# Scan-input phase: a different PSUM bank for the x_dbl projection output, with the matching guard in the input projection

A Trainium2 kernel in raw Bass, reviewed for correctness before it was run.

## The reference

~~~python
import numpy as np
import jax
import jax.numpy as jnp
def _softmax(x, axis=-1):
    return jax.nn.softmax(x, axis=axis)
def _gelu(x):
    return jax.nn.gelu(x, approximate=True)
def _silu(x):
    return jax.nn.silu(x)
def _sigmoid(x):
    return jax.nn.sigmoid(x)
def _layernorm(x, axis=-1, eps=1e-05):
    m = jnp.mean(x, axis=axis, keepdims=True)
    v = jnp.var(x, axis=axis, keepdims=True)
    return (x - m) / jnp.sqrt(v + eps)
def _scatter_add(tgt, idx, src, axis=0):
    return tgt.at[idx].add(src)
def _segment_sum(src, seg, n):
    return jax.ops.segment_sum(src, seg, n)
kernel_name = 'mk_decoder_postln_d1_seqx_r4_af7456'
def setup_inputs(seed: int=0):
    np.random.seed(seed)
    _w = jnp.asarray
    def _rec_inputs():
        import jax
        import jax.numpy as jnp
        _rk = jax.random.key(seed)
        x = 2.818e-05 + 1 * jax.random.normal(jax.random.fold_in(_rk, 1), (4, 512, 512), jnp.float32)
        _lenS = 512 - jax.random.randint(jax.random.fold_in(_rk, 7), (4,), 0, max(1, 512 // 4) + 1, jnp.int32)
        _lenS2 = 512 - jax.random.randint(jax.random.fold_in(_rk, 8), (4,), 0, max(1, 512 // 4) + 1, jnp.int32)
        _ctx_1024P = jax.random.normal(jax.random.fold_in(_rk, 11), (4, 16, 256), jnp.float32)
        _ctx_1024c = jax.random.dirichlet(jax.random.fold_in(_rk, 511), 0.3 * jnp.ones((16,), jnp.float32), (4, 512))
        _ctx_1024t = jnp.einsum('bsk,bkd->bsd', _ctx_1024c, _ctx_1024P)
        _ctx_1024t = _ctx_1024t * jax.lax.rsqrt(jnp.mean(jnp.square(_ctx_1024t)) + 1e-12) * 0.953939
        ctx_1024 = 7.22013e-05 + 1.00017 * (_ctx_1024t + 0.3 * jax.random.normal(jax.random.fold_in(_rk, 611), (4, 512, 256), jnp.float32))
        return (x, ctx_1024)
    x, ctx_1024 = _rec_inputs()
    def _L0_attn_setup():
        import jax, jax.numpy as jnp
        import numpy as np
        import math
        H = 16
        KV = 8
        D = 128
        HID = 512
        LAYER_IDX = 1
        LAMBDA_INIT = 0.8 - 0.6 * math.exp(-0.3 * LAYER_IDX)
        EPS = 1e-05
        key = jax.random.key(seed)
        ks = jax.random.split(key, 8)
        B, S = (2, 512)
        op_size = H * D + 2 * KV * D
        return {'hidden_states': jax.random.normal(ks[0], (B, S, HID), jnp.float32), 'Wqkv_w': jax.random.normal(ks[1], (op_size, HID), jnp.float32) * 0.02, 'Wqkv_b': jnp.zeros((op_size,), jnp.float32), 'lambda_q1': jax.random.normal(ks[2], (D,), jnp.float32) * 0.1, 'lambda_k1': jax.random.normal(ks[3], (D,), jnp.float32) * 0.1, 'lambda_q2': jax.random.normal(ks[4], (D,), jnp.float32) * 0.1, 'lambda_k2': jax.random.normal(ks[5], (D,), jnp.float32) * 0.1, 'subln_w': jnp.ones((2 * D,), jnp.float32), 'out_w': jax.random.normal(ks[6], (HID, H * D), jnp.float32) * 0.02, 'out_b': jnp.zeros((HID,), jnp.float32)}
    _L0_attn_all = _L0_attn_setup()
    _L0_attn_in = {k: v for k, v in _L0_attn_all.items() if k in ('Wqkv_w', 'Wqkv_b', 'lambda_q1', 'lambda_k1', 'lambda_q2', 'lambda_k2', 'subln_w', 'out_w', 'out_b')}
    del _L0_attn_all
    def _L0_xattn_setup():
        import jax, jax.numpy as jnp
        import numpy as np
        B_, L_, D_MODEL = (4, 512, 256)
        D_STATE, D_CONV, EXPAND = (16, 4, 2)
        D_INNER = EXPAND * D_MODEL
        DT_RANK = (D_MODEL + 15) // 16
        def silu(x):
            return x * jax.nn.sigmoid(x)
        key = jax.random.key(seed)
        ks = jax.random.split(key, 10)
        f32 = jnp.float32
        hidden_states = jax.random.normal(ks[0], (B_, L_, D_MODEL), dtype=f32)
        z = jax.random.normal(ks[1], (B_, D_INNER, L_), dtype=f32)
        in_proj_w = jax.random.normal(ks[2], (D_INNER, D_MODEL), dtype=f32) * 0.02
        conv_w = jax.random.normal(ks[3], (D_INNER, 1, D_CONV), dtype=f32) * 0.1
        conv_b = jax.random.normal(ks[4], (D_INNER,), dtype=f32) * 0.02
        x_proj_w = jax.random.normal(ks[5], (DT_RANK + 2 * D_STATE, D_INNER), dtype=f32) * 0.02
        dt_proj_w = jax.random.uniform(ks[6], (D_INNER, DT_RANK), dtype=f32, minval=-DT_RANK ** (-0.5), maxval=DT_RANK ** (-0.5))
        dt = jnp.exp(jax.random.uniform(ks[7], (D_INNER,), dtype=f32, minval=np.log(0.001), maxval=np.log(0.1)))
        dt_proj_b = jnp.log(jnp.expm1(dt))
        A_log = jnp.log(jnp.broadcast_to(jnp.arange(1, D_STATE + 1, dtype=f32), (D_INNER, D_STATE)))
        D = jnp.ones((D_INNER,), f32)
        return {'hidden_states': hidden_states, 'z': z, 'in_proj_w': in_proj_w, 'conv_w': conv_w, 'conv_b': conv_b, 'x_proj_w': x_proj_w, 'dt_proj_w': dt_proj_w, 'dt_proj_b': dt_proj_b, 'A_log': A_log, 'D': D}
    _L0_xattn_all = _L0_xattn_setup()
    _L0_xattn_in = {k: v for k, v in _L0_xattn_all.items() if k in ('in_proj_w', 'conv_w', 'conv_b', 'x_proj_w', 'dt_proj_w', 'dt_proj_b', 'A_log', 'D')}
    del _L0_xattn_all
    def _L0_ffn_setup():
        import jax, jax.numpy as jnp
        import numpy as np
        B, S, EMB = (4, 512, 512)
        LAT, HID = (128, 256)
        E, K = (16, 8)
        SCALE = 2.5
        def _w(key, shape, fan_in):
            return jax.random.normal(key, shape, jnp.float32) * fan_in ** (-0.5)
        def _sqrelu(x):
            return jnp.square(jax.nn.relu(x))
        key = jax.random.key(seed)
        ks = jax.random.split(key, 11)
        return {'x': jax.random.normal(ks[0], (B, S, EMB), jnp.float32), 'sw1': _w(ks[1], (HID, EMB), EMB), 'swg': _w(ks[2], (HID, EMB), EMB), 'sw2': _w(ks[3], (EMB, HID), HID), 'rw1': _w(ks[4], (E, HID, LAT), LAT), 'rwg': _w(ks[5], (E, HID, LAT), LAT), 'rw2': _w(ks[6], (E, LAT, HID), HID), 'Wg': _w(ks[7], (E, EMB), EMB), 'Wdown': _w(ks[8], (LAT, EMB), EMB), 'Wup': _w(ks[9], (EMB, LAT), LAT), 'biases': jnp.zeros((E,), jnp.float32)}
    _L0_ffn_all = _L0_ffn_setup()
    _L0_ffn_in = {k: v for k, v in _L0_ffn_all.items() if k in ('sw1', 'swg', 'sw2', 'rw1', 'rwg', 'rw2', 'Wg', 'Wdown', 'Wup', 'biases')}
    del _L0_ffn_all
    return {'x': x, 'ctx_1024': ctx_1024, 'L0_attn_Wqkv_w': _L0_attn_in['Wqkv_w'], 'L0_attn_Wqkv_b': _L0_attn_in['Wqkv_b'], 'L0_attn_lambda_q1': _L0_attn_in['lambda_q1'], 'L0_attn_lambda_k1': _L0_attn_in['lambda_k1'], 'L0_attn_lambda_q2': _L0_attn_in['lambda_q2'], 'L0_attn_lambda_k2': _L0_attn_in['lambda_k2'], 'L0_attn_subln_w': _L0_attn_in['subln_w'], 'L0_attn_out_w': _L0_attn_in['out_w'], 'L0_attn_out_b': _L0_attn_in['out_b'], 'L0_xattn_in_proj_w': _L0_xattn_in['in_proj_w'], 'L0_xattn_conv_w': _L0_xattn_in['conv_w'], 'L0_xattn_conv_b': _L0_xattn_in['conv_b'], 'L0_xattn_x_proj_w': _L0_xattn_in['x_proj_w'], 'L0_xattn_dt_proj_w': _L0_xattn_in['dt_proj_w'], 'L0_xattn_dt_proj_b': _L0_xattn_in['dt_proj_b'], 'L0_xattn_A_log': _L0_xattn_in['A_log'], 'L0_xattn_D': _L0_xattn_in['D'], 'L0_ffn_sw1': _L0_ffn_in['sw1'], 'L0_ffn_swg': _L0_ffn_in['swg'], 'L0_ffn_sw2': _L0_ffn_in['sw2'], 'L0_ffn_rw1': _L0_ffn_in['rw1'], 'L0_ffn_rwg': _L0_ffn_in['rwg'], 'L0_ffn_rw2': _L0_ffn_in['rw2'], 'L0_ffn_Wg': _L0_ffn_in['Wg'], 'L0_ffn_Wdown': _L0_ffn_in['Wdown'], 'L0_ffn_Wup': _L0_ffn_in['Wup'], 'L0_ffn_biases': _L0_ffn_in['biases']}
def reference(x, ctx_1024, L0_attn_Wqkv_w, L0_attn_Wqkv_b, L0_attn_lambda_q1, L0_attn_lambda_k1, L0_attn_lambda_q2, L0_attn_lambda_k2, L0_attn_subln_w, L0_attn_out_w, L0_attn_out_b, L0_xattn_in_proj_w, L0_xattn_conv_w, L0_xattn_conv_b, L0_xattn_x_proj_w, L0_xattn_dt_proj_w, L0_xattn_dt_proj_b, L0_xattn_A_log, L0_xattn_D, L0_ffn_sw1, L0_ffn_swg, L0_ffn_sw2, L0_ffn_rw1, L0_ffn_rwg, L0_ffn_rw2, L0_ffn_Wg, L0_ffn_Wdown, L0_ffn_Wup, L0_ffn_biases):
    import jax
    import jax.numpy as jnp
    def _L0_attn_ref(hidden_states, Wqkv_w, Wqkv_b, lambda_q1, lambda_k1, lambda_q2, lambda_k2, subln_w, out_w, out_b):
        import jax, jax.numpy as jnp
        import numpy as np
        import math
        H = 16
        KV = 8
        D = 128
        HID = 512
        LAYER_IDX = 1
        LAMBDA_INIT = 0.8 - 0.6 * math.exp(-0.3 * LAYER_IDX)
        EPS = 1e-05
        B, S, _ = hidden_states.shape
        qkv = hidden_states @ Wqkv_w.T + Wqkv_b
        q, k, v = jnp.split(qkv, [H * D, H * D + KV * D], axis=-1)
        q = q.reshape(B, S, H // 2, 2, D)
        k = k.reshape(B, S, KV // 2, 2, D)
        v = v.reshape(B, S, KV // 2, 2 * D)
        rep = H // KV
        k = jnp.repeat(k, rep, axis=2)
        v = jnp.repeat(v, rep, axis=2)
        scale = D ** (-0.5)
        causal = jnp.tril(jnp.ones((S, S), bool))
        neg = jnp.finfo(jnp.float32).min
        def attn_map(qi, ki):
            s = jnp.einsum('bqhd,bkhd->bhqk', qi, ki) * scale
            s = jnp.where(causal, s, neg)
            return jax.nn.softmax(s, axis=-1)
        p1 = attn_map(q[:, :, :, 0], k[:, :, :, 0])
        p2 = attn_map(q[:, :, :, 1], k[:, :, :, 1])
        lam1 = jnp.exp(jnp.sum(lambda_q1 * lambda_k1))
        lam2 = jnp.exp(jnp.sum(lambda_q2 * lambda_k2))
        lam = lam1 - lam2 + LAMBDA_INIT
        p = p1 - lam * p2
        o = jnp.einsum('bhqk,bkhe->bqhe', p, v)
        rms = jax.lax.rsqrt(jnp.mean(o * o, axis=-1, keepdims=True) + EPS)
        o = o * rms * subln_w
        o = o * (1.0 - LAMBDA_INIT)
        o = o.reshape(B, S, H * D)
        return o @ out_w.T + out_b
    def _L0_xattn_ref(hidden_states, z, in_proj_w, conv_w, conv_b, x_proj_w, dt_proj_w, dt_proj_b, A_log, D):
        import jax, jax.numpy as jnp
        import numpy as np
        B_, L_, D_MODEL = (4, 512, 256)
        D_STATE, D_CONV, EXPAND = (16, 4, 2)
        D_INNER = EXPAND * D_MODEL
        DT_RANK = (D_MODEL + 15) // 16
        def silu(x):
            return x * jax.nn.sigmoid(x)
        Bsz, L, _ = hidden_states.shape
        d_inner, _, d_conv = conv_w.shape
        dt_rank = dt_proj_w.shape[1]
        d_state = A_log.shape[1]
        x = jnp.einsum('bld,ed->bel', hidden_states, in_proj_w)
        xc = jax.lax.conv_general_dilated(x, conv_w, window_strides=(1,), padding=[(d_conv - 1, 0)], feature_group_count=d_inner, dimension_numbers=('NCH', 'OIH', 'NCH'))
        x = silu(xc + conv_b[None, :, None])
        x_dbl = jnp.einsum('bdl,ed->bel', x, x_proj_w)
        dt_low, Bm, Cm = jnp.split(x_dbl, [dt_rank, dt_rank + d_state], axis=1)
        dt = jnp.einsum('brl,dr->bdl', dt_low, dt_proj_w)
        dt = jax.nn.softplus(dt + dt_proj_b[None, :, None])
        A = -jnp.exp(A_log)
        dt_t = jnp.moveaxis(dt, -1, 0)
        B_t = jnp.moveaxis(Bm, -1, 0)
        C_t = jnp.moveaxis(Cm, -1, 0)
        u_t = jnp.moveaxis(x, -1, 0)
        def step(state, inp):
            d, b, c, u = inp
            dA = jnp.exp(d[..., None] * A)
            state = state * dA + (d * u)[..., None] * b[:, None, :]
            y = jnp.einsum('bdn,bn->bd', state, c)
            return (state, y)
        state0 = jnp.zeros((Bsz, d_inner, d_state), x.dtype)
        _, ys = jax.lax.scan(step, state0, (dt_t, B_t, C_t, u_t))
        y = jnp.moveaxis(ys, 0, 2)
        y = y + D[None, :, None] * x
        y = y * silu(z)
        return jnp.swapaxes(y, 1, 2)
    def _L0_ffn_ref(x, sw1, swg, sw2, rw1, rwg, rw2, Wg, Wdown, Wup, biases):
        import jax, jax.numpy as jnp
        import numpy as np
        B, S, EMB = (4, 512, 512)
        LAT, HID = (128, 256)
        E, K = (16, 8)
        SCALE = 2.5
        def _w(key, shape, fan_in):
            return jax.random.normal(key, shape, jnp.float32) * fan_in ** (-0.5)
        def _sqrelu(x):
            return jnp.square(jax.nn.relu(x))
        b, s, d = x.shape
        x2 = x.reshape(-1, d)
        shared = x2 @ sw1.T * _sqrelu(x2 @ swg.T) @ sw2.T
        xl = x2 @ Wdown.T
        probas = jax.nn.sigmoid(x2 @ Wg.T)
        _, idx = jax.lax.top_k(probas + biases, K)
        p = jnp.take_along_axis(probas, idx, axis=-1)
        p = p / p.sum(-1, keepdims=True) * SCALE
        T = x2.shape[0]
        w_dense = jnp.zeros((T, E), x2.dtype).at[jnp.arange(T)[:, None], idx].add(p)
        acc = jnp.zeros_like(xl)
        for e in range(E):
            ye = xl @ rw1[e].T * _sqrelu(xl @ rwg[e].T) @ rw2[e].T
            acc = acc + w_dense[:, e:e + 1] * ye
        out = shared + acc @ Wup.T
        return out.reshape(b, s, d)
    x = _layernorm(x + _L0_attn_ref(x, L0_attn_Wqkv_w, L0_attn_Wqkv_b, L0_attn_lambda_q1, L0_attn_lambda_k1, L0_attn_lambda_q2, L0_attn_lambda_k2, L0_attn_subln_w, L0_attn_out_w, L0_attn_out_b), axis=-1)
    x = _layernorm(x + _L0_xattn_ref(ctx_1024, x, L0_xattn_in_proj_w, L0_xattn_conv_w, L0_xattn_conv_b, L0_xattn_x_proj_w, L0_xattn_dt_proj_w, L0_xattn_dt_proj_b, L0_xattn_A_log, L0_xattn_D), axis=-1)
    x = _layernorm(x + _L0_ffn_ref(x, L0_ffn_sw1, L0_ffn_swg, L0_ffn_sw2, L0_ffn_rw1, L0_ffn_rwg, L0_ffn_rw2, L0_ffn_Wg, L0_ffn_Wdown, L0_ffn_Wup, L0_ffn_biases), axis=-1)
    return x
_drawn_inputs = setup_inputs
def setup_inputs(seed=0):
    import zlib
    import numpy as np
    out = dict(_drawn_inputs(seed))
    spreads = {'L0_attn_Wqkv_b': (0.0, 0.1),
     'L0_attn_subln_w': (1.0, 0.2),
     'L0_attn_out_b': (0.0, 0.1),
     'L0_xattn_D': (1.0, 0.6),
     'L0_ffn_biases': (0.0, 0.1)}
    factors = {'L0_attn_lambda_q2': 3.225,
     'L0_xattn_x_proj_w': 8.0,
     'L0_xattn_dt_proj_w': 8.0,
     'L0_xattn_dt_proj_b': 8.0,
     'L0_xattn_A_log': 8.0}
    for name, (base, spread) in spreads.items():
        noise = np.random.default_rng([zlib.crc32(name.encode()), seed]).standard_normal(out[name].shape)
        drawn = base * np.exp(spread * noise) if base else spread * noise
        out[name] = jnp.asarray(drawn.astype(out[name].dtype))
    for name, factor in factors.items():
        out[name] = (out[name] * factor).astype(out[name].dtype)
    return out
~~~

## The kernel before

This version failed with a data race:

~~~text
PsumBankConflict: PSUM bank conflict (core 0): PE WRITE(psX) and the earlier Activation READ(psX) both use PSUM bank 3, partitions 0-31, and nothing orders them: the earlier instruction is Activation instruction #12 and engine PE is only synchronized with Activation instructions through #10. Two engines may not access one 2048-byte PSUM bank within the same 32-partition quadrant at the same time, reads included and whether or not their bytes overlap (here partitions 0-127 on Activation and 0-47 on PE): the bank is one single-ported RAM per partition and the hardware does not arbitrate. On trn2 the NEFF runs to completion and NRT reports TRAINIUM_NC_ERROR_TYPE_PSUM_COLLISION (NRT_EXEC_COMPLETED_WITH_ERR, code 1004), a colliding read can return corrupted data and a colliding Activation or DVE write is mostly dropped; measured for every pairing of a PE write, an Activation read or write and a DVE read or write in one block, clean across quadrants and across banks. Order the two with a semaphore wait, or put them on different banks. (neuron-cc's scheduler fences such pairs, in a pass concourse does not run; Tile serializes the accesses to each PSUM bank.)
Prior Instruction I-354 : ACT Activation wait:S[conv_step]>=16 out=[dt.float32@tanh_set+1536:[[2048, 128], [1, 512]]] in=[dt.float32@psX_set+1536:[[2048, 128], [1, 512]], 0, 1, 0] func=ActivationFunctionType.Tanh  update:S[tanh_done]++1
[cut]
~~~

Parts that the change does not touch are left out, as marked.

~~~python
import math
from contextlib import ExitStack
import concourse.bass as bass
from concourse import mybir
F32 = mybir.dt.float32
F32R = mybir.dt.float32r
BF16 = mybir.dt.bfloat16
ALU = mybir.AluOpType
ACT = mybir.ActivationFunctionType
AX = mybir.AxisListType
P = 128
B, T, HID = 4, 512, 512
KT = HID // P
TT = T // P
G = 4
HD = 128
E2 = 2 * HD
QC, KC, VC = 4 * HD, 2 * HD, E2
GC = QC + KC + VC
LAMBDA_INIT = 0.8 - 0.6 * math.exp(-0.3)
SCALE = HD ** -0.5
EPS = 1e-5
NEG = -1e30
CT = 4
NS = 16
RANK = 16
TAPS = 4
CTX = 256
NE = 16
LAT = 128
TOPK = 8
ROUTE_SCALE = 2.5
ATANH = (2.0000000078777487, 0.6666631593508026, 0.40024853723499904,
         0.27961418834331303, 0.2817465726538725)
WGT = 0
SW1 = WGT + KT * NE
SWG = SW1 + KT * 256
SW2 = SWG + KT * 256
WDN = SW2 + 2 * HID
WUP = WDN + KT * LAT
RW = WUP + HID
WCOLS = RW + NE * 768
def rsqrt_newton(dve, step, y, v, tmp):
    step(dve.scalar_tensor_tensor(tmp, y, -0.5, y, ALU.mult, ALU.mult))
    step(dve.tensor_tensor(tmp, tmp, v, ALU.mult))
    step(dve.scalar_tensor_tensor(y, tmp, 1.5, y, ALU.add, ALU.mult))
def chained(engine, sem):
    count = [0]
    def step(ins):
        count[0] += 1
        ins.then_inc(sem, 1)
        engine.wait_ge(sem, count[0])
    return step
def clear(nc, sems):
    nums = [s.num for s in sems]
    assert nums == list(range(nums[0], nums[0] + len(nums)))
    nc.vector.sem_clear(range(nums[0], nums[-1] + 1))
    nc.all_engine_barrier(sem_only=True)
def setup(nc, d, s):
    with ExitStack() as ctx:
        def sb(name, shape, dt=F32):
            return ctx.enter_context(nc.sbuf_tensor(name, shape, dt))
        lams = sb("lams", [P, 4, P])
        prod = sb("lam_prod", [P, 2, P])
        lsum = sb("lam_sum", [P, 2])
        lexp = sb("lam_exp", [P, 2])
        alog = sb("alog", [P, CT * NS])
        sems = [ctx.enter_context(nc.semaphore(n)) for n in
                ("loaded", "cleared", "const_done", "lam_step", "act_step")]
        loaded, cleared, const_done, lam_step, act_step = sems
        with nc.Block() as block:
            @block.sync
            def _(sp):
                for n in range(4):
                    sp.dma_start(lams[:, n, :], d["lam"][n:n + 1, :].broadcast_to([P, P])).then_inc(loaded, 16)
                sp.dma_start(alog[:, :], d["alog"]).then_inc(loaded, 16)
                sp.dma_start(s["Dcol"][:, :], d["Dcol"]).then_inc(loaded, 16)
            @block.gpsimd
            def _(pool):
                nc.gpsimd.memset(s["ident"][:, :], 0.0).then_inc(cleared, 1)
                nc.gpsimd.memset(s["identb"][:, :], 0.0).then_inc(cleared, 1)
                nc.gpsimd.memset(s["maskb"][:, :], 0.0).then_inc(cleared, 1)
                pool.wait_ge(cleared, 3)
                for m in ("ident", "identb"):
                    nc.gpsimd.affine_select(out=s[m][:, :], in_=s[m][:, :], compare_op=ALU.not_equal, fill=1.0,
                                            base=0, pattern=[[-1, P]], channel_multiplier=1).then_inc(const_done, 1)
                nc.gpsimd.affine_select(out=s["maskb"][:, :], in_=s["maskb"][:, :], compare_op=ALU.is_ge, fill=NEG,
                                        base=0, pattern=[[-1, P]], channel_multiplier=1).then_inc(const_done, 1)
                nc.gpsimd.memset(s["ones"][:, :], 1.0).then_inc(const_done, 1)
                nc.gpsimd.memset(s["two"][:, :], 2.0).then_inc(const_done, 1)
                pool.wait_ge(const_done, 5)
            @block.vector
            def _(dve):
                step = chained(dve, lam_step)
                dve.wait_ge(loaded, 96)
                for n in range(2):
                    step(nc.vector.tensor_tensor(prod[:, n, :], lams[:, 2 * n, :], lams[:, 2 * n + 1, :], ALU.mult))
                step(nc.vector.reduce_sum(lsum[:, :], prod[:, :, :], AX.X))
                dve.wait_ge(act_step, 2)
                step(nc.vector.tensor_tensor(s["neglam"][:, :], lexp[:, 1:2], lexp[:, 0:1], ALU.subtract))
                step(nc.vector.tensor_scalar(s["neglam"][:, :], s["neglam"][:, :], -LAMBDA_INIT, None, ALU.add))
                step(nc.vector.tensor_scalar(s["negA"][:, :], s["negA"][:, :], -1.0, None, ALU.mult))
            @block.scalar
            def _(act):
                act.wait_ge(loaded, 96)
                nc.scalar.activation(s["negA"][:, :], alog[:, :], ACT.Exp).then_inc(act_step, 1)
                act.wait_ge(lam_step, 3)
                nc.scalar.activation(lexp[:, :], lsum[:, :], ACT.Exp).then_inc(act_step, 1)
def scan_inputs(nc, d, s):
    with ExitStack() as ctx:
        def sb(name, shape, dt=F32):
            return ctx.enter_context(nc.sbuf_tensor(name, shape, dt))
        win = sb("win", [P, 2, CT * P])
        wxp = sb("wxp", [P, CT, RANK + 2 * NS])
        wdt = sb("wdt", [RANK, CT * P])
        cols = sb("scan_cols", [P, CT, TAPS + 2])
        ctxT = sb("ctxT", [P, 2, 2, T])
        xpad = sb("xpad", [P, CT, TAPS - 1 + T])
        th = sb("tanh", [P, CT, T])
        u = sb("u", [P, 2, CT, T])
        xdbl = sb("xdbl", [RANK + 2 * NS, T])
        v = sb("v", [P, CT, T])
        e = sb("e", [P, CT, T])
        z = sb("z", [P, CT, T])
        z2 = sb("z2", [P, CT, T])
        dt = sb("dt", [P, CT, T])
        dtu = sb("dtu", [P, CT, T])
        ud = sb("u_skip", [P, CT, T])
        xraw = sb("x_raw", [P, KT * T])
        xhi = sb("x_split_hi", [P, KT * T], F32R)
        xlo = sb("x_split_lo", [P, KT * T], F32R)
        psX = ctx.enter_context(nc.psum_tensor("psX", [P, CT, T], F32))
        psV = ctx.enter_context(nc.psum_tensor("psV", [P, CT, T], F32))
        psD = psX[0:RANK + 2 * NS, CT - 1, :]
        names = ("in_loaded", "cols_loaded", "xp_loaded", "dt_loaded", "ctx_loaded0", "ctx_loaded1", "raw_loaded",
                 "pad_zero", "halved", "inproj_done", "pad_done", "conv_step", "tanh_done", "u_done", "xdbl_ps",
                 "xdbl_sb", "dt_ps", "v_done", "act_step", "guess_done", "recip_step", "recip_done", "z_done",
                 "square_step", "square_done", "poly_step", "dt_done", "dtu_done", "dtu_last", "x_hi", "x_lo", "ud_done",
                 "bc_stored", "xs_stored", "y_stored", "dt_stored0", "dt_stored1", "dtu_stored0", "dtu_stored1")
        sems = [ctx.enter_context(nc.semaphore(n)) for n in names]
        S = dict(zip(names, sems))
        CH = KT * T // 2
        def half(buf, h):
            return buf[:, 2 * h:2 * h + 2, :]
        with nc.Block() as block:
            @block.sync
            def _(sp):
                def load_ctx(b):
                    sp.dma_start(ctxT[:, b % 2, :, :], d["ctxT"][b].rearrange("k p t -> p k t")) \
                        .then_inc(S[f"ctx_loaded{b % 2}"], 16)
                def load_raw(b):
                    sp.dma_start(xraw[:, :].rearrange("p (k t) -> p k t", k=KT), d["xT"][b].rearrange("k p t -> p k t")) \
                        .then_inc(S["raw_loaded"], 16)
                def store(name, b, h, buf, sem):
                    sp.dma_start(d[name][b][:, 2 * h * T:2 * (h + 1) * T], half(buf, h).rearrange("p c t -> p (c t)")) \
                        .then_inc(S[sem], 16)
                sp.dma_start(win[:, :, :], d["inT"].rearrange("(k p) n -> p k n", p=P)).then_inc(S["in_loaded"], 16)
                load_ctx(0)
                sp.dma_start(cols[:, :, :], d["scan_cols"]).then_inc(S["cols_loaded"], 16)
                sp.dma_start(wxp[:, :, :], d["xpT"].rearrange("(k p) n -> p k n", p=P)).then_inc(S["xp_loaded"], 16)
                sp.dma_start(wdt[:, :], d["dtT"]).then_inc(S["dt_loaded"], 16)
                load_raw(0)
                load_ctx(1)
                for p in range(B + 1):
                    if p > 0:
                        sp.wait_ge(S["xdbl_sb"], p)
                        sp.dma_start(d["bc"][p - 1], xdbl[RANK:, :]).then_inc(S["bc_stored"], 16)
                    if p + 2 < B:
                        sp.wait_ge(S["inproj_done"], CT * (p + 1))
                        load_ctx(p + 2)
                    if p < B:
                        sp.wait_ge(S["x_lo"], 2 * (p + 1))
                        for n, buf in enumerate((xhi, xlo)):
                            sp.dma_start(d["xs"][p, n], buf[:, :].bitcast(F32)).then_inc(S["xs_stored"], 16)
                    if p + 1 < B:
                        load_raw(p + 1)
                    if p > 0:
                        sp.wait_ge(S["dt_done"], 2 * p - 1)
                        store("dt", p - 1, 0, dt, "dt_stored0")
                        sp.wait_ge(S["ud_done"], CT * p)
                        for h in range(2):
                            store("y", p - 1, h, ud, "y_stored")
                        sp.wait_ge(S["dtu_done"], 2 * p - 1)
                        store("dtu", p - 1, 0, dtu, "dtu_stored0")
                        sp.wait_ge(S["dt_done"], 2 * p)
                        store("dt", p - 1, 1, dt, "dt_stored1")
                        if p < B:
                            sp.wait_ge(S["dtu_done"], 2 * p)
                        else:
                            sp.wait_ge(S["dtu_last"], 1)
                        store("dtu", p - 1, 1, dtu, "dtu_stored1")
                sp.wait_ge(S["bc_stored"], 16 * B)
                sp.wait_ge(S["xs_stored"], 32 * B)
                sp.wait_ge(S["y_stored"], 32 * B)
                for h in range(2):
                    sp.wait_ge(S[f"dt_stored{h}"], 16 * B)
                    sp.wait_ge(S[f"dtu_stored{h}"], 16 * B)
            @block.tensor
            def _(pe):
                def project(b, c):
                    if b >= B:
                        return
                    if c == 0:
                        pe.wait_ge(S[f"ctx_loaded{b % 2}"], 16 * (b // 2 + 1))
                    if b > 0:
                        pe.wait_ge(S["u_done"], 2 * (b - 1) + c // 2 + 1)
                        if c == CT - 1:
                            pe.wait_ge(S["xdbl_sb"], b)
                    for k in range(2):
                        mm = nc.tensor.matmul(psX[:, c, :], win[:, k, c * P:(c + 1) * P], ctxT[:, b % 2, k, :],
                                              start=k == 0, stop=k == 1)
                    mm.then_inc(S["inproj_done"], 1)
                def dt_project(b, c):
                    if b < 0:
                        return
                    pe.wait_ge(S["xdbl_sb"], b + 1)
                    if b > 0:
                        pe.wait_ge(S["dt_done"], 2 * (b - 1) + c // 2 + 1)
                    nc.tensor.matmul(psV[:, c, :], wdt[:, c * P:(c + 1) * P], xdbl[0:RANK, :],
                                     start=True, stop=True).then_inc(S["dt_ps"], 1)
                pe.wait_ge(S["in_loaded"], 16)
                for p in range(B + 1):
                    project(p, 0)
                    if p == 1:
                        pe.wait_ge(S["dt_loaded"], 16)
                    dt_project(p - 1, 0)
                    dt_project(p - 1, 1)
                    project(p, 1)
                    project(p, 2)
                    project(p, 3)
                    dt_project(p - 1, 2)
                    dt_project(p - 1, 3)
                    if p < B:
                        if p == 0:
                            pe.wait_ge(S["xp_loaded"], 16)
                        for c in range(CT):
                            pe.wait_ge(S["u_done"], 2 * p + c // 2 + 1)
                            mm = nc.tensor.matmul(psD, wxp[:, c, :], u[:, p % 2, c, :], start=c == 0, stop=c == CT - 1)
                        mm.then_inc(S["xdbl_ps"], 1)
            @block.scalar
            def _(act):
                step = chained(act, S["act_step"])
                def pad(b, c):
                    if b < B:
                        act.wait_ge(S["inproj_done"], CT * b + c + 1)
                        nc.scalar.copy(xpad[:, c, TAPS - 1:], psX[:, c, :]).then_inc(S["pad_done"], 1)
                def magnitude(b, h):
                    if b >= 0:
                        for c in (2 * h, 2 * h + 1):
                            act.wait_ge(S["dt_ps"], CT * b + c + 1)
                            nc.scalar.activation(v[:, c, :], psV[:, c, :], ACT.Identity,
                                                 bias=cols[:, c, TAPS + 1:TAPS + 2]).then_inc(S["v_done"], 1)
                        act.wait_ge(S["v_done"], CT * b + 2 * h + 2)
                        step(nc.scalar.activation(half(z, h), half(v, h), ACT.Abs))
                def guess(b, h):
                    if b >= 0:
                        step(nc.scalar.activation(half(e, h), half(z, h), ACT.Exp, scale=-1.0))
                        step(nc.scalar.activation(half(z2, h), half(e, h), ACT.Ln, bias=s["two"][:, :]))
                        nc.scalar.activation(half(psV, h), half(z2, h), ACT.Exp, scale=-1.0) \
                            .then_inc(S["guess_done"], 1)
                def square(b, h):
                    if b >= 0:
                        act.wait_ge(S["z_done"], 2 * b + h + 1)
                        nc.scalar.activation(half(z2, h), half(z, h), ACT.Square).then_inc(S["square_step"], 1)
                        act.wait_ge(S["square_step"], 2 * b + h + 1)
                        nc.scalar.activation(half(psV, h), half(z2, h), ACT.Copy, scale=ATANH[4]) \
                            .then_inc(S["square_done"], 1)
                act.wait_ge(S["cols_loaded"], 16)
                for p in range(B + 1):
                    if p > 0:
                        act.wait_ge(S["xdbl_ps"], p)
                        if p > 1:
                            act.wait_ge(S["bc_stored"], 16 * (p - 1))
                        nc.scalar.copy(xdbl[:, :], psD).then_inc(S["xdbl_sb"], 1)
                    pad(p, 0)
                    magnitude(p - 1, 0)
                    pad(p, 1)
                    guess(p - 1, 0)
                    pad(p, 2)
                    pad(p, 3)
                    magnitude(p - 1, 1)
                    guess(p - 1, 1)
                    if p < B:
                        act.wait_ge(S["raw_loaded"], 16 * (p + 1))
                        if p > 0:
                            act.wait_ge(S["xs_stored"], 32 * p)
                        for n in range(2):
                            cut = slice(n * CH, (n + 1) * CH)
                            nc.scalar.copy(xhi[:, cut], xraw[:, cut]).then_inc(S["x_hi"], 1)
                    square(p - 1, 0)
                    if p < B:
                        for c in range(CT):
                            act.wait_ge(S["conv_step"], 16 * p + 8 * (c // 2) + 7 + c % 2)
                            nc.scalar.activation(th[:, c, :], psX[:, c, :], ACT.Tanh).then_inc(S["tanh_done"], 1)
                        nc.scalar.preload_act_table_set("natural_log_exp_and_others")
                    square(p - 1, 1)
                    if p > 0:
                        if p > 1:
                            act.wait_ge(S["y_stored"], 32 * (p - 1))
                        for c in range(CT):
                            nc.scalar.activation(ud[:, c, :], u[:, (p - 1) % 2, c, :], ACT.Copy,
                                                 scale=s["Dcol"][:, c:c + 1]).then_inc(S["ud_done"], 1)
            @block.gpsimd
            def _(pool):
                def scaled(b, h):
                    if b >= 0:
                        pool.wait_ge(S["recip_done"], 2 * b + h + 1)
                        nc.gpsimd.tensor_tensor(half(z, h), half(z2, h), half(e, h), ALU.mult) \
                            .then_inc(S["z_done"], 1)
                def drive(b, h):
                    pool.wait_ge(S["dt_done"], 2 * b + h + 1)
                    if b > 0:
                        pool.wait_ge(S[f"dtu_stored{h}"], 16 * b)
                    nc.gpsimd.tensor_tensor(half(dtu, h), half(dt, h), half(u[:, b % 2], h), ALU.mult) \
                        .then_inc(S["dtu_done"], 1)
                nc.gpsimd.memset(xpad[:, :, 0:TAPS - 1], 0.0).then_inc(S["pad_zero"], 1)
                for p in range(B + 1):
                    scaled(p - 1, 0)
                    scaled(p - 1, 1)
                    if p < B:
                        for n in range(2):
                            cut = slice(n * CH, (n + 1) * CH)
                            pool.wait_ge(S["x_hi"], 2 * p + n + 1)
                            nc.gpsimd.tensor_tensor(xlo[:, cut], xraw[:, cut], xhi[:, cut].bitcast(F32), ALU.subtract) \
                                .then_inc(S["x_lo"], 1)
                    if p > 0:
                        drive(p - 1, 0)
                        if p < B:
                            drive(p - 1, 1)
            @block.vector
            def _(dve):
                step = chained(dve, S["poly_step"])
                def convolve(b, h):
                    if b >= B:
                        return
                    for n in range(2 * TAPS):
                        j, c = n // 2, 2 * h + n % 2
                        if j == 0:
                            dve.wait_ge(S["pad_done"], CT * b + c + 1)
                            ins = nc.vector.tensor_scalar(psX[:, c, :], xpad[:, c, 0:T], cols[:, c, 0:1],
                                                          cols[:, c, TAPS:TAPS + 1], ALU.mult, ALU.add)
                        else:
                            dve.wait_ge(S["conv_step"], 16 * b + 8 * h + n - 1)
                            ins = nc.vector.scalar_tensor_tensor(psX[:, c, :], xpad[:, c, j:j + T],
                                                                 cols[:, c, j:j + 1], psX[:, c, :],
                                                                 ALU.mult, ALU.add)
                        ins.then_inc(S["conv_step"], 1)
                def reciprocal(b, h):
                    if b >= 0:
                        dve.wait_ge(S["guess_done"], 2 * b + h + 1)
                        nc.vector.scalar_tensor_tensor(half(z2, h), half(e, h), 2.0, half(psV, h), ALU.add, ALU.mult) \
                            .then_inc(S["recip_step"], 1)
                        dve.wait_ge(S["recip_step"], 2 * b + h + 1)
                        nc.vector.scalar_tensor_tensor(half(z2, h), half(z2, h), 2.0, half(psV, h),
                                                       ALU.subtract, ALU.mult).then_inc(S["recip_done"], 1)
                def silu(b, h):
                    if b < B:
                        dve.wait_ge(S["tanh_done"], CT * b + 2 * h + 2)
                        dve.wait_ge(S["conv_step"], 16 * b + 8 * h + 8)
                        if b >= 2:
                            dve.wait_ge(S["dtu_done"], 2 * (b - 2) + h + 1)
                            dve.wait_ge(S["ud_done"], CT * (b - 1))
                        nc.vector.scalar_tensor_tensor(half(u[:, b % 2], h), half(th, h), 1.0, half(psX, h),
                                                       ALU.add, ALU.mult).then_inc(S["u_done"], 1)
                def softplus(b, h):
                    if b < 0:
                        return
                    dve.wait_ge(S["square_done"], 2 * b + h + 1)
                    q = half(psV, h)
                    for n in (3, 2, 1):
                        step(nc.vector.scalar_tensor_tensor(q, q, ATANH[n], half(z2, h), ALU.add, ALU.mult))
                    step(nc.vector.scalar_tensor_tensor(q, q, ATANH[0], half(z, h), ALU.add, ALU.mult))
                    if b > 0:
                        dve.wait_ge(S[f"dt_stored{h}"], 16 * b)
                        dve.wait_ge(S["dtu_done"], 2 * (b - 1) + h + 1)
                    nc.vector.scalar_tensor_tensor(half(dt, h), half(v, h), 0.0, q, ALU.max, ALU.subtract) \
                        .then_inc(S["dt_done"], 1)
                dve.wait_ge(S["cols_loaded"], 16)
                nc.vector.tensor_scalar(cols[:, :, 0:TAPS + 1], cols[:, :, 0:TAPS + 1], 0.5, None, ALU.mult) \
                    .then_inc(S["halved"], 1)
                dve.wait_ge(S["halved"], 1)
                dve.wait_ge(S["pad_zero"], 1)
                for p in range(B + 1):
                    convolve(p, 0)
                    reciprocal(p - 1, 0)
                    convolve(p, 1)
                    reciprocal(p - 1, 1)
                    softplus(p - 1, 0)
                    silu(p, 0)
                    silu(p, 1)
                    softplus(p - 1, 1)
                dve.wait_ge(S["dt_done"], 2 * B)
                nc.vector.tensor_tensor(half(dtu, 1), half(dt, 1), half(u[:, (B - 1) % 2], 1), ALU.mult) \
                    .then_inc(S["dtu_last"], 1)
        clear(nc, sems)
Q_TILES = (1, 2, 0, 3)
IT = G * B
NU_ATT = 8 * IT
NM = 4 * IT
NPROJ = 8 * IT
AHEAD = 7
TILE_COL = (QC, QC + HD, 0, HD, 2 * HD, 3 * HD, QC + KC, QC + KC + HD)
NPIECE = B * CT * NS
NSTATE = B * NS
NDRIVE = 2 * NSTATE
NB = 2
NSTAGE = 12
# ... lines 408 to 413 left out
W_AT = {}
for _g in range(1, G):
    W_AT.update(split_pairs(_g))
VB_AT = {8 * (4 * _g - 1) + 4: _g for _g in range(1, G)}
def attend_and_scan(nc, d, s):
    with ExitStack() as ctx:
        def sb(name, shape, dt=F32):
            return ctx.enter_context(nc.sbuf_tensor(name, shape, dt))
        def pair(name, shape):
            return sb(name + "_hi", shape, F32R), sb(name + "_lo", shape, F32R)
        def ps(name, shape):
            return ctx.enter_context(nc.psum_tensor(name, shape, F32))
# ... lines 426 to 472 left out
        sems = [ctx.enter_context(nc.semaphore(n)) for n in names]
        S = dict(zip(names, sems))
# ... lines 475 to 484 left out
        with nc.Block() as block:
            @block.sync
            def _(sp):
# ... lines 488 to 511 left out
                def load_b(n):
                    b, r = divmod(n, NS)
                    sp.dma_start(Bn[:, n % NB, :], d["bc"][b][r:r + 1, :].broadcast_to([P, T])) \
                        .then_inc(S[f"b_loaded{n % NB}"], 16)
                def load_c(n):
                    b, r = divmod(n, NS)
                    sp.dma_start(Cn[:, n % NB, :], d["bc"][b][NS + r:NS + r + 1, :].broadcast_to([P, T])) \
                        .then_inc(S[f"c_loaded{n % NB}"], 16)
                def acc_rows(name, m):
# ... lines 521 to 528 left out
                def store_y(b, h):
                    sp.wait_ge(S["piece_done"], 2 * NS * (b + 1) - 1 + h)
                    sp.dma_start(d["y"][b][:, 2 * h * T:2 * (h + 1) * T], half(y, h)).then_inc(S["y_stored"], 16)
                load_stage(0)
# ... lines 533 to 557 left out
                for p in range(NM + 2):
                    b, r = divmod(p, NS)
                    if p < NM and p % 4 == 0 and p // 4 + 1 < IT:
                        sp.wait_ge(S["proj_done"], 2 * p + 7)
                        load_x(p // 4 + 1, 0)
                        sp.wait_ge(S["proj_done"], 2 * p + 8)
                        load_x(p // 4 + 1, 1)
                    if r == NS - 1 and b + 1 < B:
                        sp.wait_ge(S["dA_done"], 64 * (b + 1) - 2)
                        load_half(dt, "dt", b + 1, 0)
# ... lines 568 to 578 left out
                    if 1 <= p < NSTATE - 1:
                        sp.wait_ge(S["gated"], 2 * p)
                        load_c(p + 1)
                    if r == NS - 1 and b + 1 < B:
                        sp.wait_ge(S["dbu_done"], 2 * NS * (b + 1))
                        load_half(dtu, "dtu", b + 1, 1)
                        sp.wait_ge(S["dA_done"], 64 * (b + 1))
# ... lines 586 to 596 left out
                    if r == 0 and 0 < b < B:
                        store_y(b - 1, 0)
                    if r == NS - 2 and b + 1 < B:
                        sp.wait_ge(S["dbu_done"], 2 * NS * (b + 1) - 1)
                        load_half(dtu, "dtu", b + 1, 0)
                    if 2 <= p < NM:
# ... lines 603 to 717 left out
            def _(act):
# ... lines 719 to 801 left out
                def decay(i):
                    b, r = divmod(i, CT * NS)
                    state, ct = divmod(r, CT)
                    if i > 0:
# ... lines 806 to 808 left out
                    nc.scalar.activation(dA[:, :], dt[:, ct, :], ACT.Exp,
                                         scale=s["negA"][:, ct * NS + state:ct * NS + state + 1]) \
                        .then_inc(S["dA_done"], 1)
                nc.scalar.preload_act_table_set("natural_log_exp_and_others")
# ... lines 813 to 1014 left out
            def _(pool):
                def drive(k):
                    state, h = divmod(k, 2)
                    b, r = divmod(state, NS)
                    pool.wait_ge(S[f"b_loaded{state % NB}"], 16 * (state // NB + 1))
                    if r == 0:
# ... lines 1021 to 1028 left out
                for k in range(NDRIVE):
                    state, h = divmod(k, 2)
                    b, r = divmod(state, NS)
                    pool.wait_ge(S["scan_done"], 2 * k + 2)
                    pool.wait_ge(S[f"c_loaded{state % NB}"], 16 * (state // NB + 1))
# ... lines 1034 to 1044 left out
PREPARE = {
# ... lines 1046 to 1067 left out
PSUM_KINDS = ("turn", "x2T", "gate")
UNITS = [("s", 0, t) for t in range(2)] + [("e", e, t) for e in range(NE) for t in range(2)]
NU = len(UNITS)
LAG = 3
BASE, EXPERT = 832, 768
CHUNKS = [(BASE * n, BASE * (n + 1)) for n in range(5)] + [(RW + EXPERT * e, RW + EXPERT * (e + 1)) for e in range(NE)]
NCH = len(CHUNKS)
SLOT = [n % 3 for n in range(8)] + [(3, 4, 0, 1)[n % 4] for n in range(NCH - 8)]
FEED = {2: tuple(range(11, NCH))}
USES = [SLOT[:n].count(SLOT[n]) for n in range(NCH)]
EARLY = 10
SPLIT_AT = {0: (10,), 1: (11, 12)}
SPLIT_AT.update({n: (n + 11,) for n in range(2, 10)})
def expert_phase(nc, d, s):
    with ExitStack() as ctx:
        def sb(name, shape, dt=F32):
            return ctx.enter_context(nc.sbuf_tensor(name, shape, dt))
        def pair(name, shape):
            return sb(name + "_hi", shape, F32R), sb(name + "_lo", shape, F32R)
        def ps(name, shape):
            return ctx.enter_context(nc.psum_tensor(name, shape, F32))
# ... lines 1089 to 1091 left out
        X = [sb(f"x{n}", [P, TT, HID]) for n in range(2)]
# ... lines 1093 to 1127 left out
        S = {n: ctx.enter_context(nc.semaphore(n)) for n in names}
# ... lines 1129 to 1269 left out
        G_AT = {user: i for i, user in enumerate(gring)}
# ... lines 1271 to 1291 left out
        with nc.Block() as block:
            @block.sync
            def _(sp):
# ... lines 1295 to 1301 left out
                for b in range(B):
# ... lines 1303 to 1305 left out
                    for e in range(NE):
                        E = NE * b + e
# ... lines 1308 to 1329 left out
            def _(pe):
                def up(b, n):
                    kind, e, t = UNITS[n]
                    N = NU * b + n
# ... lines 1334 to 1354 left out
                def down(b, n):
                    _, e, t = UNITS[n]
                    N = NU * b + n
# ... lines 1358 to 1363 left out
                def shared(b, t):
                    N = NU * b
# ... lines 1366 to 1428 left out
            def _(act):
                def relu_square(b, n):
                    N = NU * b + n
# ... lines 1432 to 1439 left out
                def high(b, n):
                    N = NU * b + n
# ... lines 1442 to 1514 left out
            def _(pool):
# ... lines 1516 to 1523 left out
                for b in range(B):
                    for n in range(NU):
                        _, e, t = UNITS[n]
                        if n >= 2:
                            E = NE * b + e
                            N = NU * b + n
# ... lines 1530 to 1539 left out
            def _(dve):
# ... lines 1541 to 1560 left out
                def low(b, n):
                    N = NU * b + n
# ... lines 1563 to 1565 left out
                def prod(b, n):
                    N = NU * b + n
# ... lines 1568 to 1634 left out
def layer(nc, d):
    with ExitStack() as ctx:
        def sb(name, shape, dt=F32):
            return ctx.enter_context(nc.sbuf_tensor(name, shape, dt))
        s = {
            "ident": sb("ident", [P, P]), "identb": sb("identb", [P, P], BF16), "maskb": sb("maskb", [P, P], BF16),
            "ones": sb("ones", [1, P]), "neglam": sb("neglam", [P, 1]), "negA": sb("negA", [P, CT * NS]),
            "Dcol": sb("Dcol", [P, CT]), "two": sb("two", [P, 1]),
        }
# ... lines 1644 to 1647 left out
def lay_out(inputs):
# ... lines 1649 to 1654 left out
    NQ, NK = G * QC, G * KC
# ... lines 1656 to 1688 left out
SCRATCH = {"acc": (B * T, HID), "dt": (B, P, CT * T), "dtu": (B, P, CT * T),
           "bc": (B, 2 * NS, T), "xs": (B, 2, P, KT * T), "y": (B, P, CT * T), "wT": (B, NE, T)}
def kernel(**inputs):
    import numpy as np
# ... lines 1693 to 1696 left out
    for name, a in lay_out(inputs).items():
        a = np.ascontiguousarray(a)
        arrays[f"in_{name}"] = a
        d[name] = nc.dram_tensor(f"in_{name}", a.shape, mybir.dt.from_np(a.dtype), kind="ExternalInput").ap()
    for name, shape in SCRATCH.items():
        d[name] = nc.dram_tensor(f"scratch_{name}", shape, F32, kind="Internal").ap()
    d["out"] = nc.dram_tensor("out", (B * T, HID), F32, kind="ExternalOutput").ap()
# ... lines 1704 to 1707 left out
~~~

## The change

The x_dbl projection accumulates into a 48-partition slice of `psX`, and its first matmuls start as soon as the first half of `u` is ready. The slice moves to channel tile 1, whose convolution, tanh and silu are already finished when that first half is signalled. The projection can then overlap the tanh and silu of the second half without sharing a bank. The wait on `xdbl_sb`, which protects the result until it has been copied out, moves to the next batch's projection into the same tile.

~~~diff
--- before.py
+++ after.py
@@ -130,9 +130,9 @@
         xhi = sb("x_split_hi", [P, KT * T], F32R)
         xlo = sb("x_split_lo", [P, KT * T], F32R)
         psX = ctx.enter_context(nc.psum_tensor("psX", [P, CT, T], F32))
         psV = ctx.enter_context(nc.psum_tensor("psV", [P, CT, T], F32))
-        psD = psX[0:RANK + 2 * NS, CT - 1, :]
+        psD = psX[0:RANK + 2 * NS, 1, :]
         names = ("in_loaded", "cols_loaded", "xp_loaded", "dt_loaded", "ctx_loaded0", "ctx_loaded1", "raw_loaded",
                  "pad_zero", "halved", "inproj_done", "pad_done", "conv_step", "tanh_done", "u_done", "xdbl_ps",
                  "xdbl_sb", "dt_ps", "v_done", "act_step", "guess_done", "recip_step", "recip_done", "z_done",
                  "square_step", "square_done", "poly_step", "dt_done", "dtu_done", "dtu_last", "x_hi", "x_lo", "ud_done",
@@ -203,9 +203,9 @@
                     if c == 0:
                         pe.wait_ge(S[f"ctx_loaded{b % 2}"], 16 * (b // 2 + 1))
                     if b > 0:
                         pe.wait_ge(S["u_done"], 2 * (b - 1) + c // 2 + 1)
-                        if c == CT - 1:
+                        if c == 1:
                             pe.wait_ge(S["xdbl_sb"], b)
                     for k in range(2):
                         mm = nc.tensor.matmul(psX[:, c, :], win[:, k, c * P:(c + 1) * P], ctxT[:, b % 2, k, :],
                                               start=k == 0, stop=k == 1)
~~~

## The check

The check is the build for the chip, then a run in the instruction-level simulator with its race detector on. The run must end, and the outputs must be finite and agree with the reference within bounds. The ways it can end:

A. it passes
B. a data race: two accesses to the same memory (SBUF, PSUM or DRAM) that nothing orders, a PSUM bank conflict among them
C. a semaphore race: a wait that different increments can meet, or an increment or clear that is not ordered with a wait and can change what the wait sees
D. deadlock or hang: instructions wait on each other for ever, whether the build finds the cycle, the simulator stops, or the run times out
E. NaN or inf turns up in an output or on the way
F. wrong values: finite, but they differ from the reference by more than the check allows
G. a read of memory that was never written or still holds another tile's data, or an access out of bounds
H. the build refuses the kernel: no space, an operand or instruction that the hardware rules do not allow, or a check of the builder such as low-precision accumulation
I. the chip stops the program with an error

## The review, before the run

**The moved bank.** The first x_dbl matmul of trip p waits for `u_done >= 2p+1`.
- That increment comes from `silu(p,0)`, which reads banks 0 and 1 after `tanh_done >= 4p+2`. Both DVE and ACT are therefore finished with bank 1.
- Tanh for c=2,3, the second convolution half and `silu(p,1)` touch only banks 2 and 3. The reported conflict is closed.

**Copy-out and reuse.** ACT copies `psD` after `xdbl_ps >= p`, and `project(p,1)` now waits for `xdbl_sb >= p`.
- `project(p,3)` no longer needs that wait; its bank is covered by `u_done >= 2p`.
- There is no new cycle, because `dt_project(p-1,0)` comes earlier on PE and already waits for the same value.
- The four x_dbl matmuls form one unbroken group in bank 1. Later projections open with `start`, so accumulation is safe.

**psV.** PE writes bank c only after `dt_done` of the previous batch's half. The order ACT guess, DVE reciprocal, Pool z, ACT square, DVE polynomial is chained by `guess_done`, `recip_done`, `z_done` and `square_done`. Safe.

**Convolution counts.** Tanh waits for 16p+7, 8, 15 and 16, which are exactly the last steps for c=0..3. Safe.

**Other buffers.**
- `xpad` and `th`: ordered by `u_done`, then PE, then `inproj_done`. Safe.
- `u`: `silu` waits for `dtu_done` and `ud_done`; the PE readers are ordered through the `xdbl` chain. Safe.
- `xdbl`, `ud`, `xhi`, `xlo`, `xraw`: guarded by `bc_stored`, `y_stored`, `xs_stored` and `x_lo`. Safe.
- `dt`: `softplus` waits for `dt_stored{h} >= 16b` and for `dtu_done`. Safe.

**Deadlock.** Trips 0, 1 and 2 and the drain trip were followed on all five queues. Every wait has an earlier producer, and shared DMA semaphores are waited on at totals that no later DMA can help reach.

**dtu, the place that deserves least trust.** Pool's `drive(b,h)` overwrites a half only after `pool.wait_ge(S[f"dtu_stored{h}"], 16 * b)`. Pool runs `drive(p-1,1)` only for p<B, so half 1 is handled there for b=0,1,2, and its last wait on `dtu_stored1` is for 32.

For b=3 the second half is computed on DVE, behind only `dve.wait_ge(S["dt_done"], 2 * B)`. At p=3, SP issued `store("dtu", p - 1, 1, dtu, "dtu_stored1")`, which reads that same half for b=2 and raises `dtu_stored1` to 48. No engine waits for 48 before the DVE write. The only later wait is SP's final one for 64.

Possible indirect orderings for that DMA read:
- `softplus(3,1)` waits for `dt_stored1 >= 48`. That is the store SP issued before the dtu store, so its completion proves nothing about the later one. The Trainium skill's page "DMA: Bandwidth & Descriptors" also says that completion is not FIFO per issuing engine.
- `softplus(3,1)` waits for `dtu_done >= 6`. This orders Pool's old write before DVE's, but it is also what releases SP to start the store.
- ACT at p=4 waits for `bc_stored >= 48`, then `y_stored >= 96`. Both belong to stores issued earlier in SP's trip 3.
- Pool's `drive(3,0)` waits for `dtu_stored0 >= 48`. That is the other half, and DVE does not wait for that drive.

The DMA read of `dtu[:, 2:4, :]` for b=2 and the DVE write for b=3 are thus unordered. In time the store has probably finished, so values would likely be right, but a happens-before detector should report it. The earlier failure stopped at p=0, so that run never reached this line.

**Build and numerics.** Only a bank index and a loop condition change. `psD` is still [48, 512] fp32 in one bank, so there is no new risk. The cut later phases are untouched and could not be checked.

The doubt left is whether that tail already ran cleanly in an older version.

A 0.23, B 0.67, C 0.02, D 0.03, E 0.01, F 0.02, G 0.01, H 0.01, I 0.00

Forecast: B.

## The result

The version failed with a data race.

~~~text
RaceCondition: Single-core race (core 0)
WRITE(dtu) without proper synchronization with prior op READ(dtu) that updates dtu_stored1 to 48, but this WRITE only waited on dtu_stored1 >= 32. The prior op is SDMA packets on HWDGE queue of SP (qSPDynamicHW) engines 0,1,2,3,4,5,6,7,8,9,10,11,12,13,14,15 (#46 on engine 0).
Prior Instruction I-180 :  SP DMACopy wait:S[dtu_done]>=6 out=[dt.float32@scratch_dtu_set+525312:[[2048, 128], [1, 1024]]] in=[dt.float32@dtu_set+1024:[[2048, 128], [1, 1024]]] queue=qSPDynamicHW mode=Copy oob_is_err=True cce_op=AluOpType.bypass single_packet=False ant_dge_precooked=True  update:S[dtu_stored1]+=16
Current Instruction I-922 : DVE TensorTensor wait:S[dt_done]>=8 out=[dt.float32@dtu_set+1024:[[2048, 128], [1, 1024]]] in=[dt.float32@dt_set+1024:[[2048, 128], [1, 1024]], dt.float32@u_set+3072:[[4096, 128], [1, 1024]]] op=AluOpType.mult  update:S[dtu_last]++1
~~~

## The repair

A later version passed the same check. Against the failing version:

~~~diff
--- before.py
+++ after.py
@@ -100,18 +100,19 @@
                 step(nc.vector.tensor_tensor(s["neglam"][:, :], lexp[:, 1:2], lexp[:, 0:1], ALU.subtract))
                 step(nc.vector.tensor_scalar(s["neglam"][:, :], s["neglam"][:, :], -LAMBDA_INIT, None, ALU.add))
                 step(nc.vector.tensor_scalar(s["negA"][:, :], s["negA"][:, :], -1.0, None, ALU.mult))
             @block.scalar
             def _(act):
                 act.wait_ge(loaded, 96)
                 nc.scalar.activation(s["negA"][:, :], alog[:, :], ACT.Exp).then_inc(act_step, 1)
                 act.wait_ge(lam_step, 3)
                 nc.scalar.activation(lexp[:, :], lsum[:, :], ACT.Exp).then_inc(act_step, 1)
+        clear(nc, sems)
 def scan_inputs(nc, d, s):
     with ExitStack() as ctx:
         def sb(name, shape, dt=F32):
             return ctx.enter_context(nc.sbuf_tensor(name, shape, dt))
         win = sb("win", [P, 2, CT * P])
         wxp = sb("wxp", [P, CT, RANK + 2 * NS])
         wdt = sb("wdt", [RANK, CT * P])
         cols = sb("scan_cols", [P, CT, TAPS + 2])
         ctxT = sb("ctxT", [P, 2, 2, T])
@@ -384,18 +385,19 @@
                     convolve(p, 0)
                     reciprocal(p - 1, 0)
                     convolve(p, 1)
                     reciprocal(p - 1, 1)
                     softplus(p - 1, 0)
                     silu(p, 0)
                     silu(p, 1)
                     softplus(p - 1, 1)
                 dve.wait_ge(S["dt_done"], 2 * B)
+                dve.wait_ge(S["dtu_stored1"], 16 * (B - 1))
                 nc.vector.tensor_tensor(half(dtu, 1), half(dt, 1), half(u[:, (B - 1) % 2], 1), ALU.mult) \
                     .then_inc(S["dtu_last"], 1)
         clear(nc, sems)
 Q_TILES = (1, 2, 0, 3)
 IT = G * B
 NU_ATT = 8 * IT
 NM = 4 * IT
 NPROJ = 8 * IT
 AHEAD = 7
~~~

## Which parts matter

Each of these was run through the same check:

- only the part of the repair at lines 109 to 109 (from `def scan_inputs(nc, d, s):`) of the failing version: failed with a data race, as before

## Why

**The fault.** Half 1 of `dtu` has two writers. Pool's `drive(b, 1)` computes it for b = 0, 1 and 2, because `drive(p - 1, 1)` stands under `if p < B:`. DVE computes it for b = 3 after its trip loop. Pool guards each overwrite with `pool.wait_ge(S[f"dtu_stored{h}"], 16 * b)`. The DVE copy of that job has only `dve.wait_ge(S["dt_done"], 2 * B)` directly in front of it.

**The numbers.** In SP's trip p = 3, `sp.wait_ge(S["dtu_done"], 2 * p)` is a wait for 6, which matches the tool's `wait:S[dtu_done]>=6`. The store that follows is for batch 2, half 1. The output offset confirms this: 2·128·2048 + 1024 = 525312. It is the third store on `dtu_stored1`, so it raises the count to 48.

The message credits the DVE write with 32. That fits `drive(2, 1)`, which waits for 16·2 = 32 before it makes `dtu_done` 6. `softplus(3, 1)` on DVE then waits for `dtu_done >= 2·2 + 1 + 1 = 6`, so DVE inherits Pool's 32. The same `dtu_done = 6` also releases SP to start the store. One event therefore frees both the store and the DVE path, and nothing leads from the store's end to the DVE write.

The nearby waits do not help. `softplus(3, 1)` waits for `dt_stored1 >= 48`, but that `dt` store is issued before the `dtu` store. `dt_done >= 8`, the wait shown on the current instruction, comes from DVE's own `softplus`.

**What the change did.** The diff does not touch this tail. The earlier version's report names, as the prior instruction, a tanh with `wait:S[conv_step]>=16`; with 16·p + 8·(c // 2) + 7 + c % 2 this is p = 0, c = 3. The new run reached the write that needs `dt_done` 8, which lies beyond all four x_dbl projections, and reported no bank conflict. So the move to bank 1, with its guard in `project`, removed the first failure and uncovered the next.

**The repair.** `dve.wait_ge(S["dtu_stored1"], 16 * (B - 1))` waits for 48. The fourth store on that semaphore cannot start until `dtu_last` is raised after the DVE write, so 48 can only mean that the first three stores have all completed. This orders the read before the overwrite, so it is a cure and does not merely quiet the check. It adds no cycle: the awaited store needs only `dtu_done` 6 and SP's earlier work.

The other added line, `clear(nc, sems)` at the end of `setup`, does not remove this race. Run alone, it failed with a data race as before. The `dve.wait_ge` line alone was not run; by the code it should remove this report.

**Not settled.** Whether the passing version also needs the `clear` is not shown. `scan_inputs` already ends with such a call and `setup` did not. The failing run reported nothing that points to left-over semaphore values.

## On a chip

The hazard is real on a chip, though it depends on timing: if the batch 2 store is still reading when DVE writes, `scratch_dtu` can receive some batch 3 values in batch 2's rows, and `attend_and_scan` loads that scratch. The page "DMA: Bandwidth & Descriptors" of the Trainium skill says that only the full completion count shows a transfer is finished and that completion is not FIFO per issuing engine. Much work lies between the store and the write, so a run may well come out right; no chip run is shown.

## The review in hindsight

The review chose B and named the exact pair: the DMA read of half 1 for batch 2 and the DVE write for batch 3, with 48 raised and 32 waited for.

The deciding step was to list each writer of `dtu` separately. That showed that "Pool runs `drive(p-1,1)` only for p<B", so the last batch's write had moved to another engine without the guard. The review then tried to close the suspicion through `dt_stored1`, `dtu_done`, ACT's waits and `dtu_stored0`, and showed why each failed. It also saw that the earlier run had stopped at p = 0, so that run was no evidence for the tail.

Its claim that bank 1 closes the first conflict held as well: the run passed every x_dbl projection.

One gap had no part in this failure. The review did not remark that `setup` ends without `clear(nc, sems)` while `scan_inputs` ends with it; the later version adds that line.

## What to carry to other kernels

When the last trip of a loop is handed to a different engine, copy every guard of the original writer, including the wait for the store that still reads the buffer. An inherited wait carries only the value the other engine had waited for, here 32 where 48 was needed. A wait on an earlier DMA of the same queue says nothing about a later one. When a change removes the first reported failure, check the untouched code that the earlier run never reached.
